# Two cross-interaction layers with batch normalisation, summed over the embedding axis

A Trainium2 kernel in Tile, and a series of changes to it. Each change is traced through the code, then its result is given.

The kernel walks 65,536 sites in 64 tiles of 1024 columns, twice. The first layer multiplies field pairs on VectorE into `zpool` tiles, adds the 16 leftover pairs as three bf16 pieces in `p3` tiles that `spread` copies into place, and accumulates both on TensorE in PSUM; `finish1` takes statistics, stores 64 channels to `h` in DRAM and keeps the other 64 in `ds` for `sums1`. After `batchnorm`, a small matmul with `sel` moves scale and shift to the partition layout of the second layer, where `load2` reads `h` back in broadcast form, `normalize` applies them and `unit2` multiplies and accumulates over 16 weight blocks. The instructions are written in software-pipelined order, and semaphores derived from the tile accesses order the engines and DMAs. Rotating slots per tag (`x`, `r`, `p3`, `q`, `z`, `ps`) limit how far one stage runs ahead of another.

## The reference

~~~python
import numpy as np
import jax
import jax.numpy as jnp
def _softmax(x, axis=-1):
    return jax.nn.softmax(x, axis=axis)
def _gelu(x):
    return jax.nn.gelu(x, approximate=True)
def _silu(x):
    return jax.nn.silu(x)
def _sigmoid(x):
    return jax.nn.sigmoid(x)
def _layernorm(x, axis=-1, eps=1e-5):
    m = jnp.mean(x, axis=axis, keepdims=True)
    v = jnp.var(x, axis=axis, keepdims=True)
    return (x - m) / jnp.sqrt(v + eps)
def _scatter_add(tgt, idx, src, axis=0):
    return tgt.at[idx].add(src)
def _segment_sum(src, seg, n):
    return jax.ops.segment_sum(src, seg, n)
kernel_name = 'mk_rec_standalone_d1_rec_eca47e'
def setup_inputs(seed: int = 0):
    np.random.seed(seed)
    _w = jnp.asarray
    def _rec_inputs():
        import jax
        import jax.numpy as jnp
        _rk = jax.random.key(seed)
        r_x = -0.000520686 + 1.00062 * jax.random.normal(jax.random.fold_in(_rk, 1), (4096, 32, 16), jnp.float32)
        return r_x
    r_x = _rec_inputs()
    def _L0_rec_setup():
        import jax, jax.numpy as jnp
        import numpy as np
        EPS = 1e-05
        ROWS, FIELDS, EMB = (4096, 32, 16)
        def _batchnorm(h, gamma, beta):
            mean = jnp.mean(h, axis=(0, 2), keepdims=True)
            var = jnp.var(h, axis=(0, 2), keepdims=True)
            return (h - mean) * jax.lax.rsqrt(var + EPS) * gamma[None, :, None] + beta[None, :, None]
        def _cin_layer(out, x, W, b, gamma, beta):
            r, _, e = x.shape
            h = jnp.einsum('rne,rfe->rnfe', out, x).reshape(r, -1, e)
            h = jnp.einsum('rce,oc->roe', h, W) + b[None, :, None]
            return _batchnorm(h, gamma, beta)
        key = jax.random.key(seed)
        k = jax.random.split(key, 5)
        x = jax.random.normal(k[0], (ROWS, FIELDS, EMB), dtype=jnp.float32)
        W1 = jax.random.normal(k[1], (128, 1024), dtype=jnp.float32) * (1.0 / np.sqrt(1024))
        b1 = jax.random.normal(k[2], (128,), dtype=jnp.float32) * 0.01
        W2 = jax.random.normal(k[3], (128, 2048), dtype=jnp.float32) * (1.0 / np.sqrt(2048))
        b2 = jax.random.normal(k[4], (128,), dtype=jnp.float32) * 0.01
        g1 = jnp.ones((128,), jnp.float32)
        beta1 = jnp.zeros((128,), jnp.float32)
        g2 = jnp.ones((128,), jnp.float32)
        beta2 = jnp.zeros((128,), jnp.float32)
        return {'x': x, 'W1': W1, 'b1': b1, 'g1': g1, 'beta1': beta1, 'W2': W2, 'b2': b2, 'g2': g2, 'beta2': beta2}
    _L0_rec_all = _L0_rec_setup()
    _L0_rec_in = {k: v for k, v in _L0_rec_all.items() if k in ('W1', 'b1', 'g1', 'beta1', 'W2', 'b2', 'g2', 'beta2', )}
    del _L0_rec_all
    return {
        "r_x": r_x,
        "L0_rec_W1": _L0_rec_in["W1"],
        "L0_rec_b1": _L0_rec_in["b1"],
        "L0_rec_g1": _L0_rec_in["g1"],
        "L0_rec_beta1": _L0_rec_in["beta1"],
        "L0_rec_W2": _L0_rec_in["W2"],
        "L0_rec_b2": _L0_rec_in["b2"],
        "L0_rec_g2": _L0_rec_in["g2"],
        "L0_rec_beta2": _L0_rec_in["beta2"],
    }
def reference(r_x, L0_rec_W1, L0_rec_b1, L0_rec_g1, L0_rec_beta1, L0_rec_W2, L0_rec_b2, L0_rec_g2, L0_rec_beta2):
    import jax
    import jax.numpy as jnp
    def _L0_rec_ref(x, W1, b1, g1, beta1, W2, b2, g2, beta2):
        import jax, jax.numpy as jnp
        import numpy as np
        EPS = 1e-05
        ROWS, FIELDS, EMB = (4096, 32, 16)
        def _batchnorm(h, gamma, beta):
            mean = jnp.mean(h, axis=(0, 2), keepdims=True)
            var = jnp.var(h, axis=(0, 2), keepdims=True)
            return (h - mean) * jax.lax.rsqrt(var + EPS) * gamma[None, :, None] + beta[None, :, None]
        def _cin_layer(out, x, W, b, gamma, beta):
            r, _, e = x.shape
            h = jnp.einsum('rne,rfe->rnfe', out, x).reshape(r, -1, e)
            h = jnp.einsum('rce,oc->roe', h, W) + b[None, :, None]
            return _batchnorm(h, gamma, beta)
        h1 = _cin_layer(x, x, W1, b1, g1, beta1)
        out, direct1 = (h1[:, :64], h1[:, 64:])
        direct2 = _cin_layer(out, x, W2, b2, g2, beta2)
        agg = jnp.concatenate([direct1, direct2], axis=1)
        return agg.sum(axis=-1)
    y = _L0_rec_ref(r_x, L0_rec_W1, L0_rec_b1, L0_rec_g1, L0_rec_beta1, L0_rec_W2, L0_rec_b2, L0_rec_g2, L0_rec_beta2)
    return y
~~~

## The kernel

This version passes the check below.

~~~python
from contextlib import ExitStack
import concourse.bass as bass
import concourse.tile as tile
from concourse import mybir
from concourse._compat import with_exitstack
FP = mybir.dt.float32
BF = mybir.dt.bfloat16
AF = mybir.ActivationFunctionType
ALU = mybir.AluOpType
AX = mybir.AxisListType
P = 128
ROWS, FIELDS, EMB = 4096, 32, 16
SITES = ROWS * EMB
T = 1024
NT = SITES // T
BLK = 512
KEEP = 64
EPS = 1e-5
OFF_A, OFF_B, OFF_D = (1, 1), (0, 5), (18, -3)
XROWS = 50
SB = 8
PARTS = [(0, 3), (48, 3), (96, 2)]
FIRST1, LAST1 = [512, 512], [512, 256, 256]
START, MID = 11, (20, 6)
FIRST2, LAST2 = [256, 256, 512], [512, 256, 256]
def fields(off):
    return [
        (off[0] + (2 * gh + gl) * off[1] + i) % FIELDS
        for gh in range(2) for i in range(FIELDS) for gl in range(2)
    ]
def pairs():
    a, b, d = (fields(o) for o in (OFF_A, OFF_B, OFF_D))
    c = b[64:] + b[:64]
    return [list(zip(*xy)) for xy in ((a, b), (a, d), (c, d), (b, d))]
SQUARES = next(m for m, c in enumerate(pairs()) if any(n == f for n, f in c))
def segments(first, last):
    found = []
    for t in range(NT):
        c = 0
        for w in first if t == 0 else last if t == NT - 1 else [T]:
            found.append((t, c, w))
            c += w
    return found
def blocks(w):
    return [slice(k, min(k + BLK, w)) for k in range(0, w, BLK)]
@with_exitstack
def tile_cin(ctx: ExitStack, tc: tile.TileContext, x, w1, w2, wl, bn, sel, out):
    nc = tc.nc
    const = ctx.enter_context(tc.tile_pool(name="const", bufs=1))
    dram = ctx.enter_context(tc.tile_pool(name="dram", bufs=1, space=bass.MemoryType.DRAM))
    psum = ctx.enter_context(tc.tile_pool(name="psum", bufs=4, space=bass.MemoryType.PSUM))
    xpool = ctx.enter_context(tc.tile_pool(name="xpool", bufs=4))
    rpool = ctx.enter_context(tc.tile_pool(name="rpool", bufs=9))
    ppool = ctx.enter_context(tc.tile_pool(name="ppool", bufs=2))
    qpool = ctx.enter_context(tc.tile_pool(name="qpool", bufs=4))
    zpool = ctx.enter_context(tc.tile_pool(name="zpool", bufs=5))
    ctx.enter_context(tc.manual_schedule())
    def ctile(name, shape, dtype=FP):
        return const.tile(shape, dtype, tag=name, name=name)
    def xat(t, row, col, dims):
        return bass.AP(x.tensor, x.offset + (t * XROWS + row) * T + col, dims)
    w1_sb = ctile("w1", [P, 4, P])
    w1m_sb = ctile("w1m", [P, 4, P])
    small = ctile("small", [P, 10 + SB])
    w2_sb = ctile("w2", [P, 16, P])
    sel_sb = ctile("sel", [KEEP, P + 8])
    wl1_sb = ctile("wl1", [P, P], BF)
    zeros = ctile("zeros", [P, BLK], BF)
    wl2_sb = ctile("wl2", [P, SB, P], BF)
    d1 = const.tile([P, ROWS // 2], FP, tag="d", name="d1")
    columns = [small[:, k : k + 1] for k in range(10 + SB)]
    (b1, g1, beta1, b2, g2, beta2, unequal), part, mine = columns[:7], columns[7:10], columns[10:]
    def pair_weights(m):
        if m == SQUARES:
            nc.vector.scalar_tensor_tensor(
                w1_sb[:, m, :], w1m_sb[:, m, :], unequal, w1_sb[:, m, :], ALU.mult, ALU.add
            )
        else:
            nc.vector.tensor_tensor(w1_sb[:, m, :], w1_sb[:, m, :], w1m_sb[:, m, :], ALU.add)
    def split(value, first, second, third, rest):
        nc.scalar.copy(first, value)
        yield
        nc.vector.tensor_tensor(rest, value, first, ALU.subtract)
        nc.scalar.copy(second, rest)
        yield
        nc.vector.tensor_tensor(third, rest, second, ALU.subtract)
    def leftover_weights():
        wl_sb = rpool.tile([P, T], FP, tag="r", name="wl")[:, : 4 * P].rearrange("p (a b c) -> p a b c", a=2, b=2)
        nc.gpsimd.dma_start(wl_sb, wl)
        yield
        w = rpool.tile([P, T], FP, tag="r", name="wlw")[:, : 2 * P].rearrange("p (a c) -> p a c", a=2)
        rest = rpool.tile([P, T], FP, tag="r", name="wlr")[:, : 2 * P].rearrange("p (a c) -> p a c", a=2)
        p = ppool.tile([P, 3, T], BF, tag="p3", name="wlp")[:, :, : 2 * P].rearrange("p k (a c) -> p k a c", a=2)
        nc.vector.tensor_tensor(w, wl_sb[:, :, 0, :], wl_sb[:, :, 1, :], ALU.add)
        yield from split(w, p[:, 0], p[:, 1], p[:, 2], rest)
        nc.vector.tensor_scalar(wl1_sb, p[:, 0, 0], part[0], None, ALU.mult)
        for k in (1, 2):
            nc.vector.scalar_tensor_tensor(wl1_sb, p[:, k, 0], part[k], wl1_sb, ALU.mult, ALU.add)
        for g in range(SB):
            if g == 2:
                yield
            nc.vector.tensor_scalar(wl2_sb[:, g, :], p[:, 2, 1], mine[g], None, ALU.mult)
        yield
    def keep_warm(n):
        ps = psum.tile([P, T], FP, tag="ps", name="warm")
        for _ in range(n):
            nc.tensor.matmul(ps[:, :BLK], zeros[:, :P], zeros, start=True, stop=True)
    count = {}
    def statistics(ps, w, stats):
        for b in blocks(w):
            n = count.get(id(stats), 0)
            nc.vector.bn_stats(stats[:, n, :], ps[:, b])
            count[id(stats)] = n + 1
    def sums(d, row, h):
        w = h.shape[1]
        nc.vector.tensor_reduce(
            d[:, row : row + w // EMB], h.rearrange("p (r e) -> p r e", e=EMB), AX.X, ALU.add
        )
    def batchnorm(stats, bias, gamma, beta, l):
        mv, ve, sd, r, rg, c, mean = (
            ctile(f"{n}{l}", [P, 2 if n == "mv" else 1]) for n in ("mv", "ve", "sd", "r", "rg", "c", "mean")
        )
        ss = ctile(f"ss{l}", [P, 3])
        nc.vector.bn_aggr(mv, stats.rearrange("p a b -> p (a b)"))
        nc.vector.tensor_scalar(ve, mv[:, 1:2], EPS, None, ALU.add)
        nc.scalar.activation(sd, ve, AF.Sqrt)
        nc.vector.tensor_scalar(mean, mv[:, 0:1], bias, -1.0, ALU.add, ALU.mult)
        nc.vector.reciprocal(r, sd)
        nc.vector.tensor_scalar(c, r, r, ve, ALU.mult, ALU.mult)
        nc.vector.tensor_scalar(rg, r, gamma, None, ALU.mult)
        nc.vector.tensor_scalar(c, c, -0.5, 1.5, ALU.mult, ALU.add)
        nc.vector.tensor_tensor(ss[:, 0:1], rg, c, ALU.mult)
        nc.vector.scalar_tensor_tensor(ss[:, 1:2], mean, ss[:, 0:1], beta, ALU.mult, ALU.add)
        return ss
    h = [dram.tile([KEEP, T], FP, tag=f"h{t}", name=f"h{t}") for t in range(NT)]
    segs = segments(FIRST1, LAST1)
    N = len(segs)
    stats1 = const.tile([P, sum(len(blocks(w)) for *_, w in segs), 6], FP, tag="stats", name="stats1")
    xs, zs, pss, ls, ps3, qs, ds = {}, {}, {}, {}, {}, {}, {}
    def load1(s):
        t, c0, w = segs[s]
        xt = xs[s] = xpool.tile([P, 4, T], FP, tag="x", name="xt")
        for k, off in ((2, OFF_B), (0, OFF_A), (3, OFF_D)):
            for gh in range(2):
                nc.sync.dma_start(
                    xt[KEEP * gh : KEEP * (gh + 1), k, :w],
                    xat(t, off[0] + 2 * gh * off[1], c0, [[T, FIELDS], [off[1] * T, 2], [1, w]]),
                )
    def load_leftover(t, c0, w):
        ls[t, c0] = [rpool.tile([P, T], FP, tag="r", name="l") for _ in range(2)]
        for k, l in enumerate(ls[t, c0]):
            nc.sync.dma_start(l[:, :w], xat(t, 16 * k, c0, [[XROWS * T, SB], [T, 16], [1, w]]))
    def leftover(t, c0, w):
        if t not in ps3:
            ps3[t] = ppool.tile([P, 3, T], BF, tag="p3", name="p3")
        p3 = ps3[t][:, :, c0 : c0 + w]
        l, m = (one[:, :w] for one in ls.pop((t, c0)))
        nc.vector.tensor_tensor(l, l, m, ALU.mult)
        yield from split(l, p3[:, 0], p3[:, 1], p3[:, 2], m)
    def spread(s, queue=nc.sync):
        t, c0, w = segs[s]
        q = qs[s] = qpool.tile([P, T], BF, tag="q", name="q")
        g = 16 * (t % SB)
        for k, (row, copies) in enumerate(PARTS):
            src = ps3[t - t % SB][g : g + 16, k, c0 : c0 + w]
            queue.dma_start(
                q[row : row + 16 * copies, :w], src.unsqueeze(1).to_broadcast([16, copies, w])
            )
    def turn(s):
        xt, w = xs[s], segs[s][2]
        nc.scalar.copy(xt[:KEEP, 1, :w], xt[KEEP:, 2, :w])
        nc.scalar.copy(xt[KEEP:, 1, :w], xt[:KEEP, 2, :w])
    def products1(s):
        xt, w = xs.pop(s), segs[s][2]
        zs[s] = []
        for u, (one, two) in enumerate(((0, slice(2, 4)), (3, slice(1, 3)))):
            z = zpool.tile([P, 2, T], FP, tag="z", name="z")
            if s == 0:
                for k in range(2):
                    pair_weights(2 * u + k)
                    nc.vector.tensor_tensor(z[:, k, :w], xt[:, one, :w], xt[:, two, :w][:, k, :], ALU.mult)
            else:
                nc.vector.tensor_tensor(
                    z[:, :, :w], xt[:, one, :w].unsqueeze(1).to_broadcast([P, 2, w]), xt[:, two, :w], ALU.mult
                )
            zs[s] += [z[:, 0, :], z[:, 1, :]]
    def matmul1(s):
        ps = pss[s] = psum.tile([P, T], FP, tag="ps", name="ps")
        for b in blocks(segs[s][2]):
            for m, z in enumerate(zs[s]):
                nc.tensor.matmul(ps[:, b], w1_sb[:, m, :], z[:, b], start=(m == 0), stop=False)
        del zs[s]
    def matmul1_leftover(s):
        t, c0, w = segs[s]
        ps, q, p3 = pss[s], qs.pop(s), ps3[t - t % SB][:, 2, c0 : c0 + w]
        for b in blocks(w):
            nc.tensor.matmul(ps[:, b], wl1_sb, q[:, b], start=False, stop=False)
            nc.tensor.matmul(ps[:, b], wl2_sb[:, t % SB, :], p3[:, b], start=False, stop=True)
    def finish1(s):
        t, c0, w = segs[s]
        ps = pss.pop(s)
        statistics(ps, w, stats1)
        kt = rpool.tile([P, T], FP, tag="r", name="kt")
        nc.scalar.activation(kt[:KEEP, :w], ps[:KEEP, :w], AF.Identity, bias=b1[:KEEP])
        nc.gpsimd.dma_start(h[t][:, c0 : c0 + w], kt[:KEEP, :w])
        half, odd = t // 2, t % 2
        if not odd and c0 == 0:
            ds[half] = rpool.tile([P, T], FP, tag="r", name="dt")
        nc.scalar.activation(
            ds[half][KEEP * odd : KEEP * (odd + 1), c0 : c0 + w], ps[KEEP:, :w], AF.Identity, bias=b1[KEEP:]
        )
    def sums1(s):
        t, c0, w = segs[s]
        if t % 2 and c0 + w == T:
            sums(d1, t // 2 * (T // EMB), ds.pop(t // 2))
    segs2 = segments(FIRST2, LAST2)
    N2 = len(segs2)
    bs, rs = {}, {}
    def load2(s):
        t, c0, w = segs2[s]
        bs[s] = xpool.tile([P, 4, T], FP, tag="x", name="b")
        nc.sync.dma_start(bs[s][:, :, :w], xat(t, 0, c0, [[0, 16], [T, FIELDS], [1, w]]))
        for i in range(4):
            r = rs[s, i] = rpool.tile([P, T], FP, tag="r", name="r")
            src = h[t][16 * i : 16 * (i + 1), c0 : c0 + w]
            nc.sync.dma_start(r[:, :w], src.unsqueeze(1).to_broadcast([16, 8, w]))
    one = ctile("one", [P, 1])
    nc.vector.memset(one, 1.0)
    nc.vector.memset(zeros, 0.0)
    nc.scalar.activation(one, one, AF.Sqrt)
    nc.gpsimd.dma_start(w1_sb[:, 0, :], w1[0, :, 0, :])
    nc.gpsimd.dma_start(w1m_sb[:, 0, :], w1[1, :, 0, :])
    nc.gpsimd.dma_start(w1_sb[:, 1:, :], w1[0, :, 1:, :])
    nc.gpsimd.dma_start(w1m_sb[:, 1:, :], w1[1, :, 1:, :])
    nc.gpsimd.dma_start(small, bn)
    weights = leftover_weights()
    next(weights)
    lead = len(FIRST1) + 2
    parts = [leftover(*segs[s]) for s in range(len(FIRST1))]
    for s in range(3):
        load1(s)
    for s in range(len(FIRST1)):
        load_leftover(*segs[s])
    load1(3)
    keep_warm(START)
    for s in range(lead):
        turn(s)
        products1(s)
        matmul1(s)
        if s < 2:
            next(weights)
            if s == 1:
                next(weights)
        if s >= 2:
            next(parts[0], None)
            next(parts[1], None)
    for p in parts:
        next(p, None)
    for s in range(lead, lead + 2):
        load1(s)
    for s in range(lead):
        spread(s, nc.gpsimd if s % 2 else nc.sync)
    load1(lead + 2)
    load_leftover(SB, 0, T)
    spread(lead)
    spread(lead + 1)
    turn(lead)
    products1(lead)
    next(weights, None)
    turn(lead + 1)
    for s in range(lead):
        matmul1_leftover(s)
        finish1(s)
        sums1(s)
    parts = leftover(SB, 0, T)
    for s in range(lead, N):
        t, c0, w = segs[s]
        if s + 3 < N:
            load1(s + 3)
        if t % SB == 0 and t + SB < NT:
            load_leftover(t + SB, 0, T)
            parts = leftover(t + SB, 0, T)
        if s + 2 < N:
            spread(s + 2)
        if 12 <= t < 20:
            m = 2 * (t - 12)
            nc.sync.dma_start(w2_sb[:, m : m + 2, :], w2[:, m : m + 2, :])
        if t == 20:
            nc.sync.dma_start(sel_sb, sel)
        if s == N - 2:
            load2(0)
        if s + 2 < N:
            turn(s + 2)
        if s + 1 < N:
            products1(s + 1)
        if t == 4 or t % SB in (1, 3, 5):
            next(parts, None)
        matmul1(s)
        matmul1_leftover(s)
        if s > lead:
            finish1(s - 1)
            sums1(s - 1)
    finish1(N - 1)
    keep_warm(MID[0])
    ss1 = batchnorm(stats1, b1, g1, beta1, 1)
    ssm = ctile("ssm", [KEEP, 4, 2])
    nc.vector.tensor_tensor(
        ssm,
        ss1[:KEEP, 0:2].unsqueeze(1).to_broadcast([KEEP, 4, 2]),
        sel_sb[:, P:].rearrange("p (i k) -> p i k", k=2),
        ALU.mult,
    )
    ps_ss = psum.tile([P, T], FP, tag="ps", name="ps_ss")
    nc.tensor.matmul(ps_ss[:, :8], sel_sb[:, :P], ssm.rearrange("p i k -> p (i k)"), start=True, stop=True)
    keep_warm(MID[1])
    ssa = ctile("ssa", [P, 4, 2])
    nc.vector.tensor_copy(ssa.rearrange("p i k -> p (i k)"), ps_ss[:, :8])
    def normalize(s, i):
        r, w = rs[s, i], segs2[s][2]
        nc.scalar.activation(r[:, :w], r[:, :w], AF.Identity, scale=ssa[:, i, 0:1], bias=ssa[:, i, 1:2])
    def unit2(s, i, g):
        w = segs2[s][2]
        ps, r, b = pss[s], rs[s, i], bs[s]
        z = zpool.tile([P, 2, T], FP, tag="z", name="z")
        nc.vector.tensor_tensor(
            z[:, :, :w], r[:, :w].unsqueeze(1).to_broadcast([P, 2, w]), b[:, 2 * g : 2 * g + 2, :w], ALU.mult
        )
        for j in range(2):
            m = 4 * i + 2 * g + j
            for k in blocks(w):
                nc.tensor.matmul(ps[:, k], w2_sb[:, m, :], z[:, j, k], start=(m == 0), stop=(m == 15))
    def sums2(s):
        t, c0, w = segs2[s]
        sums(d2, (t * T + c0) // EMB, pss.pop(s)[:, :w])
    for i in range(4):
        normalize(0, i)
    for s in range(N2):
        pss[s] = psum.tile([P, T], FP, tag="ps", name="ps")
        if s + 1 < N2:
            load2(s + 1)
        for i in range(4):
            for g in range(2):
                unit2(s, i, g)
            if s + 1 < N2:
                normalize(s + 1, i)
            if i == 1 and s >= 1:
                if s == 1:
                    d2 = const.tile([P, ROWS], FP, tag="d2", name="d2")
                    stats2 = const.tile(
                        [P, sum(len(blocks(w)) for *_, w in segs2), 6], FP, tag="stats", name="stats2"
                    )
                statistics(pss[s - 1], segs2[s - 1][2], stats2)
                sums2(s - 1)
            if s == 0 and i == 0:
                sums1(N - 1)
                direct = ctile("direct", [P, 2])
                for odd in range(2):
                    to = slice(KEEP * odd, KEEP * (odd + 1))
                    nc.vector.tensor_copy(direct[to, 0:1], ss1[KEEP:, 0:1])
                    nc.vector.tensor_scalar(direct[to, 1:2], ss1[KEEP:, 1:2], float(EMB), None, ALU.mult)
                nc.gpsimd.tensor_scalar(d1, d1, direct[:, 0:1], direct[:, 1:2], ALU.mult, ALU.add)
                for odd in range(2):
                    nc.gpsimd.dma_start(
                        out[:KEEP].rearrange("p (t o r) -> p t o r", o=2, r=T // EMB)[:, :, odd, :],
                        d1[KEEP * odd : KEEP * (odd + 1)].rearrange("p (t r) -> p t r", r=T // EMB),
                    )
    statistics(pss[N2 - 1], segs2[-1][2], stats2)
    ss2 = batchnorm(stats2, b2, g2, beta2, 2)
    sums2(N2 - 1)
    bs2 = ctile("bs2", [P, 1])
    nc.vector.scalar_tensor_tensor(bs2, b2, ss2[:, 0:1], ss2[:, 1:2], ALU.mult, ALU.add)
    nc.vector.tensor_scalar(ss2[:, 2:3], bs2, float(EMB), None, ALU.mult)
    c = 0
    for q, n in enumerate((256, 768, 1024, 1024, 1024)):
        o = d2[:, c : c + n]
        nc.vector.tensor_scalar(o, o, ss2[:, 0:1], ss2[:, 2:3], ALU.mult, ALU.add)
        (nc.sync if q % 2 == 0 else nc.scalar).dma_start(out[KEEP:, c : c + n], o)
        c += n
def kernel(**inputs):
    import numpy as np
    import concourse.bacc as bacc
    from concourse.bass_utils import run_bass_kernel_spmd
    x = np.asarray(inputs["r_x"])
    w1 = np.asarray(inputs["L0_rec_W1"])
    w2 = np.asarray(inputs["L0_rec_W2"])
    xt = x.reshape(NT, T // EMB, FIELDS, EMB).transpose(0, 2, 1, 3).reshape(NT, FIELDS, T)
    xt = np.concatenate([xt, xt[:, : XROWS - FIELDS]], axis=1)
    w1nf = w1.reshape(P, FIELDS, FIELDS).transpose(1, 2, 0)
    idx = np.array(pairs()).transpose(2, 1, 0)
    w1t = np.stack([w1nf[idx[0], idx[1]], w1nf[idx[1], idx[0]]])
    p = np.arange(P)
    i1 = np.concatenate([np.repeat(np.arange(16), copies) for _, copies in PARTS])
    k1 = np.concatenate([np.tile(np.arange(copies), 16) for _, copies in PARTS])
    wlt = np.stack([np.stack([w1nf[i, i + 16], w1nf[i + 16, i]], axis=1) for i in (i1, p % 16)], axis=1)
    w2t = np.ascontiguousarray(w2.reshape(P, 4, 16, 8, 4).transpose(2, 3, 1, 4, 0)).reshape(P, 16, P)
    rows = np.zeros((P, 4 + SB), np.float32)
    rows[:, 0] = [n != f for n, f in pairs()[SQUARES]]
    rows[p, 1 + k1] = 1.0
    rows[p, 4 + p // 16] = 1.0
    bn = np.stack(
        [np.asarray(inputs[f"L0_rec_{k}"]) for k in ("b1", "g1", "beta1", "b2", "g2", "beta2")], axis=1
    )
    bn = np.concatenate([bn, rows], axis=1)
    n = np.arange(KEEP)
    sel = np.zeros((KEEP, P + 8), np.float32)
    sel[:, :P] = n[:, None] % 16 == p // 8
    sel[:, P:] = n[:, None] // 16 == np.arange(8) // 2
    nc = bacc.Bacc("TRN2", target_bir_lowering=False, num_devices=1)
    arrays, args = {}, []
    for name, a in (("x", xt), ("w1", w1t), ("w2", w2t), ("wl", wlt), ("bn", bn), ("sel", sel)):
        a = np.ascontiguousarray(a)
        arrays[f"in_{name}"] = a
        args.append(
            nc.dram_tensor(f"in_{name}", a.shape, mybir.dt.from_np(a.dtype), kind="ExternalInput").ap()
        )
    out = nc.dram_tensor("out", (KEEP + P, ROWS), FP, kind="ExternalOutput").ap()
    with tile.TileContext(nc) as tc:
        tile_cin(tc, *args, out)
    r = run_bass_kernel_spmd(nc, [arrays], core_ids=[0])
    return np.ascontiguousarray(r.results[0]["out"].T)
~~~

## The check

Each version is built for the chip and then run in the instruction-level simulator with its race detector on. The run must end, and the outputs must be finite and agree with the reference within bounds. A version can fail by a data race (a PSUM bank conflict among them), a semaphore race, a deadlock, NaN or inf, wrong values, a read of memory that it has not written, or a refusal by the build. The simulator fills memory that was never written with NaN and refuses most reads of bytes that still belong to an earlier tile. Tile gives a tile its slot at its first write; tiles of one tag take their slots in the order in which the code first writes them, while other ready work may be reordered; a deadlock over slots is found when the kernel is built.

## Change 1, to the kernel above

~~~diff
--- before.py
+++ after.py
@@ -22,7 +22,7 @@
 PARTS = [(0, 3), (48, 3), (96, 2)]
 FIRST1, LAST1 = [512, 512], [512, 256, 256]
 START, MID = 11, (20, 6)
-FIRST2, LAST2 = [256, 256, 512], [512, 256, 256]
+FIRST2, LAST2 = [256, 768], [512, 256, 256]
 def fields(off):
     return [
         (off[0] + (2 * gh + gl) * off[1] + i) % FIELDS
@@ -49,18 +49,18 @@
     const = ctx.enter_context(tc.tile_pool(name="const", bufs=1))
     dram = ctx.enter_context(tc.tile_pool(name="dram", bufs=1, space=bass.MemoryType.DRAM))
     psum = ctx.enter_context(tc.tile_pool(name="psum", bufs=4, space=bass.MemoryType.PSUM))
-    xpool = ctx.enter_context(tc.tile_pool(name="xpool", bufs=4))
-    rpool = ctx.enter_context(tc.tile_pool(name="rpool", bufs=9))
+    xpool = ctx.enter_context(tc.tile_pool(name="xpool", bufs=5))
+    rpool = ctx.enter_context(tc.tile_pool(name="rpool", bufs=8))
     ppool = ctx.enter_context(tc.tile_pool(name="ppool", bufs=2))
     qpool = ctx.enter_context(tc.tile_pool(name="qpool", bufs=4))
-    zpool = ctx.enter_context(tc.tile_pool(name="zpool", bufs=5))
+    zpool = ctx.enter_context(tc.tile_pool(name="zpool", bufs=4))
     ctx.enter_context(tc.manual_schedule())
     def ctile(name, shape, dtype=FP):
         return const.tile(shape, dtype, tag=name, name=name)
     def xat(t, row, col, dims):
         return bass.AP(x.tensor, x.offset + (t * XROWS + row) * T + col, dims)
-    w1_sb = ctile("w1", [P, 4, P])
-    w1m_sb = ctile("w1m", [P, 4, P])
+    w1_both = ctile("w1", [P, 2, 4, P])
+    w1_sb, w1m_sb = w1_both[:, 0], w1_both[:, 1]
     small = ctile("small", [P, 10 + SB])
     w2_sb = ctile("w2", [P, 16, P])
     sel_sb = ctile("sel", [KEEP, P + 8])
~~~

This change merges `w1` and `w1m` into one tile `w1_both`, sets `FIRST2` to `[256, 768]`, and resizes `xpool` to 5, `rpool` to 8 and `zpool` to 4. Two things are to be checked: whether the 768-wide segment keeps each matmul within one PSUM bank and fills `stats2` exactly, and whether eight `rpool` slots let `load2(1)` proceed while `ds` awaits `sums1(N - 1)`.

`blocks(768)` yields columns 0:512 and 512:768 of a `ps` tile of 1024 fp32 columns. The Trainium skill's PSUM page gives a bank 512 fp32 values, so each matmul output lies inside one bank. `stats2` is sized by the same `blocks`: 1 + 2 rows for t = 0, 62 × 2 for the middle, 3 for t = 63, in all 130. `statistics` runs once per segment, on `pss[s - 1]` in the loop and on `pss[N2 - 1]` after it, so all 130 are written before `bn_aggr`.

At `load2(1)` the live `r` tiles are `ds[31]` and the four of `load2(0)`. The three `kt` of t = 63 free their slots when their `nc.gpsimd` stores finish, so three new tiles fit and the fourth waits. `unit2(0, 0, 0)` and `unit2(0, 0, 1)` are the last readers of `rs[0, 0]` and use nothing from `load2(1)`; their end frees the missing slot. `normalize(1, 0)` needs only the first new tile, so `sums1(N - 1)` is reached.

At the start `wl`, four `l` tiles, `wlw` and `wlr` need at most seven `r` slots. Four `z` slots hold two tiles of segment s and two of s + 1. The pools come to 164 KiB per partition and the constants to about 43 KiB, just under the ≈208 KiB that the Trainium skill's SBUF page calls usable. The halves of `w1_both` are disjoint.

Verdict: it passes the check.

Result: the version passed the check.

## Change 2, to the kernel above

~~~diff
--- before.py
+++ after.py
@@ -22,7 +22,7 @@
 PARTS = [(0, 3), (48, 3), (96, 2)]
 FIRST1, LAST1 = [512, 512], [512, 256, 256]
 START, MID = 11, (20, 6)
-FIRST2, LAST2 = [256, 256, 512], [512, 256, 256]
+FIRST2, LAST2 = [512, 512], [512, 256, 256]
 def fields(off):
     return [
         (off[0] + (2 * gh + gl) * off[1] + i) % FIELDS
@@ -49,8 +49,8 @@
     const = ctx.enter_context(tc.tile_pool(name="const", bufs=1))
     dram = ctx.enter_context(tc.tile_pool(name="dram", bufs=1, space=bass.MemoryType.DRAM))
     psum = ctx.enter_context(tc.tile_pool(name="psum", bufs=4, space=bass.MemoryType.PSUM))
-    xpool = ctx.enter_context(tc.tile_pool(name="xpool", bufs=4))
-    rpool = ctx.enter_context(tc.tile_pool(name="rpool", bufs=9))
+    xpool = ctx.enter_context(tc.tile_pool(name="xpool", bufs=5))
+    rpool = ctx.enter_context(tc.tile_pool(name="rpool", bufs=5))
     ppool = ctx.enter_context(tc.tile_pool(name="ppool", bufs=2))
     qpool = ctx.enter_context(tc.tile_pool(name="qpool", bufs=4))
     zpool = ctx.enter_context(tc.tile_pool(name="zpool", bufs=5))
@@ -116,20 +116,24 @@
         nc.vector.tensor_reduce(
             d[:, row : row + w // EMB], h.rearrange("p (r e) -> p r e", e=EMB), AX.X, ALU.add
         )
-    def batchnorm(stats, bias, gamma, beta, l):
+    def batchnorm(stats, bias, gamma, beta, l, summed=False):
         mv, ve, sd, r, rg, c, mean = (
             ctile(f"{n}{l}", [P, 2 if n == "mv" else 1]) for n in ("mv", "ve", "sd", "r", "rg", "c", "mean")
         )
-        ss = ctile(f"ss{l}", [P, 3])
+        ss = ctile(f"ss{l}", [P, 2])
         nc.vector.bn_aggr(mv, stats.rearrange("p a b -> p (a b)"))
         nc.vector.tensor_scalar(ve, mv[:, 1:2], EPS, None, ALU.add)
         nc.scalar.activation(sd, ve, AF.Sqrt)
         nc.vector.tensor_scalar(mean, mv[:, 0:1], bias, -1.0, ALU.add, ALU.mult)
+        if summed:
+            nc.vector.tensor_scalar(mean, mean, bias, float(EMB), ALU.add, ALU.mult)
+            sumbeta = ctile("sumbeta", [P, 1])
+            nc.vector.tensor_scalar(sumbeta, beta, float(EMB), None, ALU.mult)
+            beta = sumbeta
         nc.vector.reciprocal(r, sd)
         nc.vector.tensor_scalar(c, r, r, ve, ALU.mult, ALU.mult)
-        nc.vector.tensor_scalar(rg, r, gamma, None, ALU.mult)
-        nc.vector.tensor_scalar(c, c, -0.5, 1.5, ALU.mult, ALU.add)
-        nc.vector.tensor_tensor(ss[:, 0:1], rg, c, ALU.mult)
+        nc.vector.tensor_scalar(rg, r, gamma, -0.5, ALU.mult, ALU.mult)
+        nc.vector.scalar_tensor_tensor(ss[:, 0:1], c, -3.0, rg, ALU.add, ALU.mult)
         nc.vector.scalar_tensor_tensor(ss[:, 1:2], mean, ss[:, 0:1], beta, ALU.mult, ALU.add)
         return ss
     h = [dram.tile([KEEP, T], FP, tag=f"h{t}", name=f"h{t}") for t in range(NT)]
@@ -202,7 +206,7 @@
         statistics(ps, w, stats1)
         kt = rpool.tile([P, T], FP, tag="r", name="kt")
         nc.scalar.activation(kt[:KEEP, :w], ps[:KEEP, :w], AF.Identity, bias=b1[:KEEP])
-        nc.gpsimd.dma_start(h[t][:, c0 : c0 + w], kt[:KEEP, :w])
+        nc.sync.dma_start(h[t][:, c0 : c0 + w], kt[:KEEP, :w])
         half, odd = t // 2, t % 2
         if not odd and c0 == 0:
             ds[half] = rpool.tile([P, T], FP, tag="r", name="dt")
@@ -220,10 +224,14 @@
         t, c0, w = segs2[s]
         bs[s] = xpool.tile([P, 4, T], FP, tag="x", name="b")
         nc.sync.dma_start(bs[s][:, :, :w], xat(t, 0, c0, [[0, 16], [T, FIELDS], [1, w]]))
-        for i in range(4):
-            r = rs[s, i] = rpool.tile([P, T], FP, tag="r", name="r")
-            src = h[t][16 * i : 16 * (i + 1), c0 : c0 + w]
-            nc.sync.dma_start(r[:, :w], src.unsqueeze(1).to_broadcast([16, 8, w]))
+        r = rs[s] = xpool.tile([P, 4, T], FP, tag="x", name="r")
+        src = h[t].rearrange("(n i) c -> n i c", i=4)
+        if w == T:
+            src = src.rearrange("n i c -> n (i c)").unsqueeze(1).to_broadcast([16, 8, 4 * T])
+            nc.sync.dma_start(r.rearrange("p i c -> p (i c)"), src)
+        else:
+            for i in range(4):
+                nc.sync.dma_start(r[:, i, :w], src[:, i, c0 : c0 + w].unsqueeze(1).to_broadcast([16, 8, w]))
     one = ctile("one", [P, 1])
     nc.vector.memset(one, 1.0)
     nc.vector.memset(zeros, 0.0)
@@ -316,11 +324,11 @@
     ssa = ctile("ssa", [P, 4, 2])
     nc.vector.tensor_copy(ssa.rearrange("p i k -> p (i k)"), ps_ss[:, :8])
     def normalize(s, i):
-        r, w = rs[s, i], segs2[s][2]
+        r, w = rs[s][:, i], segs2[s][2]
         nc.scalar.activation(r[:, :w], r[:, :w], AF.Identity, scale=ssa[:, i, 0:1], bias=ssa[:, i, 1:2])
     def unit2(s, i, g):
         w = segs2[s][2]
-        ps, r, b = pss[s], rs[s, i], bs[s]
+        ps, r, b = pss[s], rs[s][:, i], bs[s]
         z = zpool.tile([P, 2, T], FP, tag="z", name="z")
         nc.vector.tensor_tensor(
             z[:, :, :w], r[:, :w].unsqueeze(1).to_broadcast([P, 2, w]), b[:, 2 * g : 2 * g + 2, :w], ALU.mult
@@ -365,15 +373,12 @@
                         d1[KEEP * odd : KEEP * (odd + 1)].rearrange("p (t r) -> p t r", r=T // EMB),
                     )
     statistics(pss[N2 - 1], segs2[-1][2], stats2)
-    ss2 = batchnorm(stats2, b2, g2, beta2, 2)
+    ss2 = batchnorm(stats2, b2, g2, beta2, 2, summed=True)
     sums2(N2 - 1)
-    bs2 = ctile("bs2", [P, 1])
-    nc.vector.scalar_tensor_tensor(bs2, b2, ss2[:, 0:1], ss2[:, 1:2], ALU.mult, ALU.add)
-    nc.vector.tensor_scalar(ss2[:, 2:3], bs2, float(EMB), None, ALU.mult)
     c = 0
     for q, n in enumerate((256, 768, 1024, 1024, 1024)):
         o = d2[:, c : c + n]
-        nc.vector.tensor_scalar(o, o, ss2[:, 0:1], ss2[:, 2:3], ALU.mult, ALU.add)
+        nc.vector.tensor_scalar(o, o, ss2[:, 0:1], ss2[:, 1:2], ALU.mult, ALU.add)
         (nc.sync if q % 2 == 0 else nc.scalar).dma_start(out[KEEP:, c : c + n], o)
         c += n
 def kernel(**inputs):
@@ -402,9 +407,12 @@
     )
     bn = np.concatenate([bn, rows], axis=1)
     n = np.arange(KEEP)
+    order = np.concatenate([n % 4 * 16 + n // 4, np.arange(KEEP, P)])
+    w1t, wlt = w1t[..., order], wlt[..., order]
+    bn[:, :3] = bn[order, :3]
     sel = np.zeros((KEEP, P + 8), np.float32)
-    sel[:, :P] = n[:, None] % 16 == p // 8
-    sel[:, P:] = n[:, None] // 16 == np.arange(8) // 2
+    sel[:, :P] = n[:, None] // 4 == p // 8
+    sel[:, P:] = n[:, None] % 4 == np.arange(8) // 2
     nc = bacc.Bacc("TRN2", target_bir_lowering=False, num_devices=1)
     arrays, args = {}, []
     for name, a in (("x", xt), ("w1", w1t), ("w2", w2t), ("wl", wlt), ("bn", bn), ("sel", sel)):
~~~

This change loads each second-layer `r` as one `xpool` tile from reordered first-layer channels, cuts `rpool` to 5, moves `h` stores to `nc.sync`, and refactors `batchnorm`. Two things are to be checked: whether `order`, `sel` and the `(n i)` view of `h` agree on every channel, and whether five `rpool` slots suffice for `wl`, the four `load_leftover` tiles and `wlw` at the start.

Write a first-layer row below 64 as q = 4n + i. `order[q]` is 16i + n, and it permutes the last axis of `w1t` and `wlt` and the rows of `bn[:, :3]`. The `(n i)` view puts row 4n + i in plane i of partitions 8n to 8n + 7. `sel` keeps the row with q // 4 == p // 8 and q % 4 == i, the same one, and `w2t` has channel 16i + p // 8 at that place. The channels agree.

The first `next(weights)` writes `wl`, and two `load_leftover` calls write two `l` tiles each, which fills all five slots of tag `r`. At s = 0 `nc.vector.tensor_tensor(w, wl_sb[:, :, 0, :], wl_sb[:, :, 1, :], ALU.add)` needs a sixth tile, `wlw`.

`wl` is freed only after that add has read it. An `l` tile is freed only after `split` has written at least its first piece to `ps3[0]`. `ps3[0]` shares tag `p3` with `wlp` and is first written after it, and the first write of `wlp` copies `w`, the result of the add. The add waits for a slot, and every slot waits for the add.

Verdict: it deadlocks.

Result: the version deadlocked.

~~~text
DeadlockException: Deadlock detected!
Tile wlw_230 (needed by I-233, InstTensorTensor from kernel.py::94) is waiting for a slot of tag 'r' of pool 'rpool' (bufs=5); all of that tag's slots are held by l_186, l_187, l_190, l_191, wl_163.
If the tiles on a line above must be live at the same time, raise bufs= for their tag or give some of them another tag.
  line 425, in kernel: with tile.TileContext(nc) as tc:
~~~

## Change 3, on top of change 1

~~~diff
--- before.py
+++ after.py
@@ -22,7 +22,7 @@
 PARTS = [(0, 3), (48, 3), (96, 2)]
 FIRST1, LAST1 = [512, 512], [512, 256, 256]
 START, MID = 11, (20, 6)
-FIRST2, LAST2 = [256, 768], [512, 256, 256]
+FIRST2, LAST2 = [512, 512], [512, 256, 256]
 def fields(off):
     return [
         (off[0] + (2 * gh + gl) * off[1] + i) % FIELDS
@@ -50,10 +50,10 @@
     dram = ctx.enter_context(tc.tile_pool(name="dram", bufs=1, space=bass.MemoryType.DRAM))
     psum = ctx.enter_context(tc.tile_pool(name="psum", bufs=4, space=bass.MemoryType.PSUM))
     xpool = ctx.enter_context(tc.tile_pool(name="xpool", bufs=5))
-    rpool = ctx.enter_context(tc.tile_pool(name="rpool", bufs=8))
+    rpool = ctx.enter_context(tc.tile_pool(name="rpool", bufs=5))
     ppool = ctx.enter_context(tc.tile_pool(name="ppool", bufs=2))
     qpool = ctx.enter_context(tc.tile_pool(name="qpool", bufs=4))
-    zpool = ctx.enter_context(tc.tile_pool(name="zpool", bufs=4))
+    zpool = ctx.enter_context(tc.tile_pool(name="zpool", bufs=5))
     ctx.enter_context(tc.manual_schedule())
     def ctile(name, shape, dtype=FP):
         return const.tile(shape, dtype, tag=name, name=name)
@@ -116,20 +116,24 @@
         nc.vector.tensor_reduce(
             d[:, row : row + w // EMB], h.rearrange("p (r e) -> p r e", e=EMB), AX.X, ALU.add
         )
-    def batchnorm(stats, bias, gamma, beta, l):
+    def batchnorm(stats, bias, gamma, beta, l, summed=False):
         mv, ve, sd, r, rg, c, mean = (
             ctile(f"{n}{l}", [P, 2 if n == "mv" else 1]) for n in ("mv", "ve", "sd", "r", "rg", "c", "mean")
         )
-        ss = ctile(f"ss{l}", [P, 3])
+        ss = ctile(f"ss{l}", [P, 2])
         nc.vector.bn_aggr(mv, stats.rearrange("p a b -> p (a b)"))
         nc.vector.tensor_scalar(ve, mv[:, 1:2], EPS, None, ALU.add)
         nc.scalar.activation(sd, ve, AF.Sqrt)
         nc.vector.tensor_scalar(mean, mv[:, 0:1], bias, -1.0, ALU.add, ALU.mult)
+        if summed:
+            nc.vector.tensor_scalar(mean, mean, bias, float(EMB), ALU.add, ALU.mult)
+            sumbeta = ctile("sumbeta", [P, 1])
+            nc.vector.tensor_scalar(sumbeta, beta, float(EMB), None, ALU.mult)
+            beta = sumbeta
         nc.vector.reciprocal(r, sd)
         nc.vector.tensor_scalar(c, r, r, ve, ALU.mult, ALU.mult)
-        nc.vector.tensor_scalar(rg, r, gamma, None, ALU.mult)
-        nc.vector.tensor_scalar(c, c, -0.5, 1.5, ALU.mult, ALU.add)
-        nc.vector.tensor_tensor(ss[:, 0:1], rg, c, ALU.mult)
+        nc.vector.tensor_scalar(rg, r, gamma, -0.5, ALU.mult, ALU.mult)
+        nc.vector.scalar_tensor_tensor(ss[:, 0:1], c, -3.0, rg, ALU.add, ALU.mult)
         nc.vector.scalar_tensor_tensor(ss[:, 1:2], mean, ss[:, 0:1], beta, ALU.mult, ALU.add)
         return ss
     h = [dram.tile([KEEP, T], FP, tag=f"h{t}", name=f"h{t}") for t in range(NT)]
@@ -202,7 +206,7 @@
         statistics(ps, w, stats1)
         kt = rpool.tile([P, T], FP, tag="r", name="kt")
         nc.scalar.activation(kt[:KEEP, :w], ps[:KEEP, :w], AF.Identity, bias=b1[:KEEP])
-        nc.gpsimd.dma_start(h[t][:, c0 : c0 + w], kt[:KEEP, :w])
+        nc.sync.dma_start(h[t][:, c0 : c0 + w], kt[:KEEP, :w])
         half, odd = t // 2, t % 2
         if not odd and c0 == 0:
             ds[half] = rpool.tile([P, T], FP, tag="r", name="dt")
@@ -220,10 +224,14 @@
         t, c0, w = segs2[s]
         bs[s] = xpool.tile([P, 4, T], FP, tag="x", name="b")
         nc.sync.dma_start(bs[s][:, :, :w], xat(t, 0, c0, [[0, 16], [T, FIELDS], [1, w]]))
-        for i in range(4):
-            r = rs[s, i] = rpool.tile([P, T], FP, tag="r", name="r")
-            src = h[t][16 * i : 16 * (i + 1), c0 : c0 + w]
-            nc.sync.dma_start(r[:, :w], src.unsqueeze(1).to_broadcast([16, 8, w]))
+        r = rs[s] = xpool.tile([P, 4, T], FP, tag="x", name="r")
+        src = h[t].rearrange("(n i) c -> n i c", i=4)
+        if w == T:
+            src = src.rearrange("n i c -> n (i c)").unsqueeze(1).to_broadcast([16, 8, 4 * T])
+            nc.sync.dma_start(r.rearrange("p i c -> p (i c)"), src)
+        else:
+            for i in range(4):
+                nc.sync.dma_start(r[:, i, :w], src[:, i, c0 : c0 + w].unsqueeze(1).to_broadcast([16, 8, w]))
     one = ctile("one", [P, 1])
     nc.vector.memset(one, 1.0)
     nc.vector.memset(zeros, 0.0)
@@ -316,11 +324,11 @@
     ssa = ctile("ssa", [P, 4, 2])
     nc.vector.tensor_copy(ssa.rearrange("p i k -> p (i k)"), ps_ss[:, :8])
     def normalize(s, i):
-        r, w = rs[s, i], segs2[s][2]
+        r, w = rs[s][:, i], segs2[s][2]
         nc.scalar.activation(r[:, :w], r[:, :w], AF.Identity, scale=ssa[:, i, 0:1], bias=ssa[:, i, 1:2])
     def unit2(s, i, g):
         w = segs2[s][2]
-        ps, r, b = pss[s], rs[s, i], bs[s]
+        ps, r, b = pss[s], rs[s][:, i], bs[s]
         z = zpool.tile([P, 2, T], FP, tag="z", name="z")
         nc.vector.tensor_tensor(
             z[:, :, :w], r[:, :w].unsqueeze(1).to_broadcast([P, 2, w]), b[:, 2 * g : 2 * g + 2, :w], ALU.mult
@@ -365,15 +373,12 @@
                         d1[KEEP * odd : KEEP * (odd + 1)].rearrange("p (t r) -> p t r", r=T // EMB),
                     )
     statistics(pss[N2 - 1], segs2[-1][2], stats2)
-    ss2 = batchnorm(stats2, b2, g2, beta2, 2)
+    ss2 = batchnorm(stats2, b2, g2, beta2, 2, summed=True)
     sums2(N2 - 1)
-    bs2 = ctile("bs2", [P, 1])
-    nc.vector.scalar_tensor_tensor(bs2, b2, ss2[:, 0:1], ss2[:, 1:2], ALU.mult, ALU.add)
-    nc.vector.tensor_scalar(ss2[:, 2:3], bs2, float(EMB), None, ALU.mult)
     c = 0
     for q, n in enumerate((256, 768, 1024, 1024, 1024)):
         o = d2[:, c : c + n]
-        nc.vector.tensor_scalar(o, o, ss2[:, 0:1], ss2[:, 2:3], ALU.mult, ALU.add)
+        nc.vector.tensor_scalar(o, o, ss2[:, 0:1], ss2[:, 1:2], ALU.mult, ALU.add)
         (nc.sync if q % 2 == 0 else nc.scalar).dma_start(out[KEEP:, c : c + n], o)
         c += n
 def kernel(**inputs):
@@ -402,9 +407,12 @@
     )
     bn = np.concatenate([bn, rows], axis=1)
     n = np.arange(KEEP)
+    order = np.concatenate([n % 4 * 16 + n // 4, np.arange(KEEP, P)])
+    w1t, wlt = w1t[..., order], wlt[..., order]
+    bn[:, :3] = bn[order, :3]
     sel = np.zeros((KEEP, P + 8), np.float32)
-    sel[:, :P] = n[:, None] % 16 == p // 8
-    sel[:, P:] = n[:, None] // 16 == np.arange(8) // 2
+    sel[:, :P] = n[:, None] // 4 == p // 8
+    sel[:, P:] = n[:, None] % 4 == np.arange(8) // 2
     nc = bacc.Bacc("TRN2", target_bir_lowering=False, num_devices=1)
     arrays, args = {}, []
     for name, a in (("x", xt), ("w1", w1t), ("w2", w2t), ("wl", wlt), ("bn", bn), ("sel", sel)):
~~~

This change sets `FIRST2` to `[512, 512]`, `rpool` to 5 and `zpool` to 5, puts `r` in `xpool` with reordered channels, and folds the summed bias into `batchnorm`. Two things are to be checked: whether `wlw` can get one of five `rpool` slots after `wl` and four `load_leftover` tiles are written, and whether five `xpool` slots carry both `b` and `r` across successive `load2` calls.

Tag `r` is first written by `nc.gpsimd.dma_start(wl_sb, wl)`, then by the DMAs of `load_leftover` for the two halves of tile 0, two tiles each. That is 1 + 4 = 5 of `bufs=5`. The next tile is `wlw`, output of the add in `leftover_weights` that the second `next(weights)` issues at s = 0.

The add reads `wl_sb`, so the slot of `wl` cannot return before it has run. The four `l` tiles are consumed by `parts[0]` and `parts[1]`, whose `split` must copy into `ps3[0]`. Tag `p3` is first written by `wlp`, and that write is `nc.scalar.copy(first, value)` with `wlw` as `value`. With the order as written, running the leftover work early therefore cannot help: `wlw` needs a slot, the `l` slots need `ps3[0]`, `ps3[0]` follows `wlp`, and `wlp` needs `wlw`.

In `xpool`, `load2(s + 1)` adds one `b` and one `r` to the pair of segment s, four of five slots, and the older pair is freed by `unit2`, which needs no later load. That place holds, but the circle in `rpool` closes before the first leftover product.

Verdict: it deadlocks.

Result: the version deadlocked.

~~~text
DeadlockException: Deadlock detected!
Tile wlw_229 (needed by I-232, InstTensorTensor from kernel.py::94) is waiting for a slot of tag 'r' of pool 'rpool' (bufs=5); all of that tag's slots are held by l_185, l_186, l_189, l_190, wl_162.
If the tiles on a line above must be live at the same time, raise bufs= for their tag or give some of them another tag.
  line 425, in kernel: with tile.TileContext(nc) as tc:
~~~

## Change 4, on top of change 1

~~~diff
--- before.py
+++ after.py
@@ -116,20 +116,24 @@
         nc.vector.tensor_reduce(
             d[:, row : row + w // EMB], h.rearrange("p (r e) -> p r e", e=EMB), AX.X, ALU.add
         )
-    def batchnorm(stats, bias, gamma, beta, l):
+    def batchnorm(stats, bias, gamma, beta, l, summed=False):
         mv, ve, sd, r, rg, c, mean = (
             ctile(f"{n}{l}", [P, 2 if n == "mv" else 1]) for n in ("mv", "ve", "sd", "r", "rg", "c", "mean")
         )
-        ss = ctile(f"ss{l}", [P, 3])
+        ss = ctile(f"ss{l}", [P, 2])
         nc.vector.bn_aggr(mv, stats.rearrange("p a b -> p (a b)"))
         nc.vector.tensor_scalar(ve, mv[:, 1:2], EPS, None, ALU.add)
         nc.scalar.activation(sd, ve, AF.Sqrt)
         nc.vector.tensor_scalar(mean, mv[:, 0:1], bias, -1.0, ALU.add, ALU.mult)
+        if summed:
+            nc.vector.tensor_scalar(mean, mean, bias, float(EMB), ALU.add, ALU.mult)
+            sumbeta = ctile("sumbeta", [P, 1])
+            nc.vector.tensor_scalar(sumbeta, beta, float(EMB), None, ALU.mult)
+            beta = sumbeta
         nc.vector.reciprocal(r, sd)
         nc.vector.tensor_scalar(c, r, r, ve, ALU.mult, ALU.mult)
-        nc.vector.tensor_scalar(rg, r, gamma, None, ALU.mult)
-        nc.vector.tensor_scalar(c, c, -0.5, 1.5, ALU.mult, ALU.add)
-        nc.vector.tensor_tensor(ss[:, 0:1], rg, c, ALU.mult)
+        nc.vector.tensor_scalar(rg, r, gamma, -0.5, ALU.mult, ALU.mult)
+        nc.vector.scalar_tensor_tensor(ss[:, 0:1], c, -3.0, rg, ALU.add, ALU.mult)
         nc.vector.scalar_tensor_tensor(ss[:, 1:2], mean, ss[:, 0:1], beta, ALU.mult, ALU.add)
         return ss
     h = [dram.tile([KEEP, T], FP, tag=f"h{t}", name=f"h{t}") for t in range(NT)]
@@ -202,7 +206,7 @@
         statistics(ps, w, stats1)
         kt = rpool.tile([P, T], FP, tag="r", name="kt")
         nc.scalar.activation(kt[:KEEP, :w], ps[:KEEP, :w], AF.Identity, bias=b1[:KEEP])
-        nc.gpsimd.dma_start(h[t][:, c0 : c0 + w], kt[:KEEP, :w])
+        nc.sync.dma_start(h[t][:, c0 : c0 + w], kt[:KEEP, :w])
         half, odd = t // 2, t % 2
         if not odd and c0 == 0:
             ds[half] = rpool.tile([P, T], FP, tag="r", name="dt")
@@ -220,18 +224,20 @@
         t, c0, w = segs2[s]
         bs[s] = xpool.tile([P, 4, T], FP, tag="x", name="b")
         nc.sync.dma_start(bs[s][:, :, :w], xat(t, 0, c0, [[0, 16], [T, FIELDS], [1, w]]))
-        for i in range(4):
-            r = rs[s, i] = rpool.tile([P, T], FP, tag="r", name="r")
-            src = h[t][16 * i : 16 * (i + 1), c0 : c0 + w]
-            nc.sync.dma_start(r[:, :w], src.unsqueeze(1).to_broadcast([16, 8, w]))
+        r = rs[s] = xpool.tile([P, 4, T], FP, tag="x", name="r")
+        src = h[t].rearrange("(n i) c -> n i c", i=4)
+        if w == T:
+            src = src.rearrange("n i c -> n (i c)").unsqueeze(1).to_broadcast([16, 8, 4 * T])
+            nc.sync.dma_start(r.rearrange("p i c -> p (i c)"), src)
+        else:
+            for i in range(4):
+                nc.sync.dma_start(r[:, i, :w], src[:, i, c0 : c0 + w].unsqueeze(1).to_broadcast([16, 8, w]))
     one = ctile("one", [P, 1])
     nc.vector.memset(one, 1.0)
     nc.vector.memset(zeros, 0.0)
     nc.scalar.activation(one, one, AF.Sqrt)
-    nc.gpsimd.dma_start(w1_sb[:, 0, :], w1[0, :, 0, :])
-    nc.gpsimd.dma_start(w1m_sb[:, 0, :], w1[1, :, 0, :])
-    nc.gpsimd.dma_start(w1_sb[:, 1:, :], w1[0, :, 1:, :])
-    nc.gpsimd.dma_start(w1m_sb[:, 1:, :], w1[1, :, 1:, :])
+    nc.gpsimd.dma_start(w1_both[:, :, 0, :], w1[:, :, 0, :])
+    nc.gpsimd.dma_start(w1_both[:, :, 1:, :], w1[:, :, 1:, :])
     nc.gpsimd.dma_start(small, bn)
     weights = leftover_weights()
     next(weights)
@@ -316,11 +322,11 @@
     ssa = ctile("ssa", [P, 4, 2])
     nc.vector.tensor_copy(ssa.rearrange("p i k -> p (i k)"), ps_ss[:, :8])
     def normalize(s, i):
-        r, w = rs[s, i], segs2[s][2]
+        r, w = rs[s][:, i], segs2[s][2]
         nc.scalar.activation(r[:, :w], r[:, :w], AF.Identity, scale=ssa[:, i, 0:1], bias=ssa[:, i, 1:2])
     def unit2(s, i, g):
         w = segs2[s][2]
-        ps, r, b = pss[s], rs[s, i], bs[s]
+        ps, r, b = pss[s], rs[s][:, i], bs[s]
         z = zpool.tile([P, 2, T], FP, tag="z", name="z")
         nc.vector.tensor_tensor(
             z[:, :, :w], r[:, :w].unsqueeze(1).to_broadcast([P, 2, w]), b[:, 2 * g : 2 * g + 2, :w], ALU.mult
@@ -365,15 +371,12 @@
                         d1[KEEP * odd : KEEP * (odd + 1)].rearrange("p (t r) -> p t r", r=T // EMB),
                     )
     statistics(pss[N2 - 1], segs2[-1][2], stats2)
-    ss2 = batchnorm(stats2, b2, g2, beta2, 2)
+    ss2 = batchnorm(stats2, b2, g2, beta2, 2, summed=True)
     sums2(N2 - 1)
-    bs2 = ctile("bs2", [P, 1])
-    nc.vector.scalar_tensor_tensor(bs2, b2, ss2[:, 0:1], ss2[:, 1:2], ALU.mult, ALU.add)
-    nc.vector.tensor_scalar(ss2[:, 2:3], bs2, float(EMB), None, ALU.mult)
     c = 0
     for q, n in enumerate((256, 768, 1024, 1024, 1024)):
         o = d2[:, c : c + n]
-        nc.vector.tensor_scalar(o, o, ss2[:, 0:1], ss2[:, 2:3], ALU.mult, ALU.add)
+        nc.vector.tensor_scalar(o, o, ss2[:, 0:1], ss2[:, 1:2], ALU.mult, ALU.add)
         (nc.sync if q % 2 == 0 else nc.scalar).dma_start(out[KEEP:, c : c + n], o)
         c += n
 def kernel(**inputs):
@@ -387,7 +390,7 @@
     xt = np.concatenate([xt, xt[:, : XROWS - FIELDS]], axis=1)
     w1nf = w1.reshape(P, FIELDS, FIELDS).transpose(1, 2, 0)
     idx = np.array(pairs()).transpose(2, 1, 0)
-    w1t = np.stack([w1nf[idx[0], idx[1]], w1nf[idx[1], idx[0]]])
+    w1t = np.stack([w1nf[idx[0], idx[1]], w1nf[idx[1], idx[0]]], axis=1)
     p = np.arange(P)
     i1 = np.concatenate([np.repeat(np.arange(16), copies) for _, copies in PARTS])
     k1 = np.concatenate([np.tile(np.arange(copies), 16) for _, copies in PARTS])
@@ -402,9 +405,12 @@
     )
     bn = np.concatenate([bn, rows], axis=1)
     n = np.arange(KEEP)
+    order = np.concatenate([n % 4 * 16 + n // 4, np.arange(KEEP, P)])
+    w1t, wlt = w1t[..., order], wlt[..., order]
+    bn[:, :3] = bn[order, :3]
     sel = np.zeros((KEEP, P + 8), np.float32)
-    sel[:, :P] = n[:, None] % 16 == p // 8
-    sel[:, P:] = n[:, None] // 16 == np.arange(8) // 2
+    sel[:, :P] = n[:, None] // 4 == p // 8
+    sel[:, P:] = n[:, None] % 4 == np.arange(8) // 2
     nc = bacc.Bacc("TRN2", target_bir_lowering=False, num_devices=1)
     arrays, args = {}, []
     for name, a in (("x", xt), ("w1", w1t), ("w2", w2t), ("wl", wlt), ("bn", bn), ("sel", sel)):
~~~

This change loads `w1_both` with two DMAs from a restacked `w1t`, reorders first-layer channels so `load2` fetches `r` as one `xpool` tile, and refactors `batchnorm`. Two things are to be checked: whether the axes of `w1t` match `w1_both` in both DMAs, and whether `order`, `sel`, `bn` and the `(n i)` view of `h` name the same channel everywhere.

`w1nf[idx[0], idx[1]]` has axes partition, pair block and output channel: [128, 4, 128]. Stacked on `axis=1` with its mirror it gives [128, 2, 4, 128], the shape of `w1_both`. The two DMAs move [128, 2, 128] and [128, 2, 3, 128] between equal shapes. Entry 0 of axis 1 is read as `w1_sb` and entry 1, with n and f swapped, as `w1m_sb`.

For q = 4n + i under 64, `order[q]` is 16i + n. It is applied to the output axis of `w1t` and `wlt` and to b1, g1 and beta1 in `bn[:, :3]`; rows 64 to 127 stay. `load2` puts row 4n + i in plane i of partitions 8n to 8n + 7. The `sel` matmul picks the one row with q // 4 == p // 8 and q % 4 == i, so `ssa` belongs to that row. `w2t` holds channel 16i + p // 8 at block 4i + j, the same channel. Tag `x` now holds `b` and `r` of segments s and s + 1, four of its five slots, and the older pair's last readers precede the next `load2`.

In `batchnorm`, (c − 3) times −0.5·r·gamma equals r·gamma·(1.5 − 0.5c). With `summed`, `mean` is −16 times the bias-free mean and `beta` is 16-fold, which fits sums of 16 bias-free values.

Verdict: it passes the check.

Result: the version passed the check.

## Change 5, on top of change 4

~~~diff
--- before.py
+++ after.py
@@ -390,7 +390,7 @@
     xt = np.concatenate([xt, xt[:, : XROWS - FIELDS]], axis=1)
     w1nf = w1.reshape(P, FIELDS, FIELDS).transpose(1, 2, 0)
     idx = np.array(pairs()).transpose(2, 1, 0)
-    w1t = np.stack([w1nf[idx[0], idx[1]], w1nf[idx[1], idx[0]]], axis=1)
+    w1t = np.stack([w1nf[idx[0], idx[1]], w1nf[idx[1], idx[0]]])
     p = np.arange(P)
     i1 = np.concatenate([np.repeat(np.arange(16), copies) for _, copies in PARTS])
     k1 = np.concatenate([np.tile(np.arange(copies), 16) for _, copies in PARTS])
@@ -405,12 +405,9 @@
     )
     bn = np.concatenate([bn, rows], axis=1)
     n = np.arange(KEEP)
-    order = np.concatenate([n % 4 * 16 + n // 4, np.arange(KEEP, P)])
-    w1t, wlt = w1t[..., order], wlt[..., order]
-    bn[:, :3] = bn[order, :3]
     sel = np.zeros((KEEP, P + 8), np.float32)
-    sel[:, :P] = n[:, None] // 4 == p // 8
-    sel[:, P:] = n[:, None] % 4 == np.arange(8) // 2
+    sel[:, :P] = n[:, None] % 16 == p // 8
+    sel[:, P:] = n[:, None] // 16 == np.arange(8) // 2
     nc = bacc.Bacc("TRN2", target_bir_lowering=False, num_devices=1)
     arrays, args = {}, []
     for name, a in (("x", xt), ("w1", w1t), ("w2", w2t), ("wl", wlt), ("bn", bn), ("sel", sel)):
~~~

This change edits only the host code: `w1t` is stacked on its leading axis, the `order` permutation is removed, and `sel` takes its `% 16` and `// 16` form. Two things are to be checked: whether the axes of `w1[:, :, 0, :]` and `w1[:, :, 1:, :]` match the `w1_both` slices they fill, and whether the `(n i)` view of `h` in `load2` matches `sel` and `w2t`.

`np.stack` without an axis makes `w1t` [2, 128, 4, 128], while `w1_both` is [128, 2, 4, 128]. The first DMA pairs a [128, 2, 128] destination with a [2, 128, 128] source, 32,768 elements each. `dma_start` pairs elements in row-major order whatever the split of dims, which `load2` itself uses to fill [128, 4, w] from [16, 32, w]. So partition p, set k receives source row 2p + k, where row 128k + p belongs. Partition 1 gets set 0 of pairs 2 and 3 as its two halves; only two of 256 rows land correctly. The second DMA shifts its three blocks the same way. `pair_weights` then adds unrelated weights, and every first-layer channel is wrong, including those that reach `out[:KEEP]` through `d1`.

The `(n i)` view is a second fault. Row 4n + i is now channel 4n + i, but `sel` and `w2t` expect channel 16i + n in plane i. These agree only where n = 5i, 4 channels of 64, so `out[KEEP:]` is wrong again. The weight fault comes first, since it enters with the first products; all values stay finite.

Verdict: it gives wrong values.

Result: the version gave wrong values.

~~~text
output 0 (4096, 192): relative error 1.401e+00 (under 2e-2 is asked for); farthest at (28, 51): 20.41346549987793 for -13.322553634643555
~~~
